# A change to a kernel

A Trainium2 kernel in Tile for eight cores. Each change is traced through the code before it is run; then its result is given, and at the end why.

## The inputs

From the reference program:

~~~python
kernel_name = 'mk_xattn_ffn_d1_seqx_r2_eda8ad'
~~~

The reference program's inputs, by name, type and shape, before any split over the cores:

~~~text
x: bfloat16 [2, 2048, 512]
ctx_1024: bfloat16 [2, 77, 512]
L0_xattn_Wq: bfloat16 [512, 512]
L0_xattn_Wk: bfloat16 [512, 512]
L0_xattn_Wv: bfloat16 [512, 512]
L0_xattn_Wp: bfloat16 [512, 512]
L0_xattn_bp: bfloat16 [512]
L0_xattn_lq1: bfloat16 [16]
L0_xattn_lk1: bfloat16 [16]
L0_xattn_lq2: bfloat16 [16]
L0_xattn_lk2: bfloat16 [16]
L0_xattn_subln_w: bfloat16 [32]
L0_ffn_gate_w: bfloat16 [8, 512]
L0_ffn_w_gate: bfloat16 [8, 2048, 512]
L0_ffn_w_up: bfloat16 [8, 2048, 512]
L0_ffn_w_down: bfloat16 [8, 512, 2048]
~~~

## The kernel

This version passes the check below.

~~~python
import math
import concourse.bass as bass
from concourse import mybir
from concourse.kernels.custom_comms.mesh import (
    tile_mesh_allgather_device,
    tile_mesh_alltoall_device,
    tile_mesh_reducescatter_device,
)
F32 = mybir.dt.float32
BF = mybir.dt.bfloat16
I32 = mybir.dt.int32
I16 = mybir.dt.int16
ALU = mybir.AluOpType
ACTF = mybir.ActivationFunctionType
AX = mybir.AxisListType
GROUPS = [list(range(8))]
LAM_INIT = 0.8 - 0.6 * math.exp(-0.3 * 4)
EPS = 1e-5
C8 = ("core_a", "core_b", "hbm")
def input_shard_spec():
    return {
        "x": (None, C8, None),
        "L0_ffn_w_gate": (C8, None, None),
        "L0_ffn_w_up": (C8, None, None),
        "L0_ffn_w_down": (C8, None, None),
    }
def kernel(tc, ins, outs):
    nc = tc.nc
    out = outs[0]
    with (
        tc.sbuf_pool(name="const", bufs=1) as cp,
        tc.sbuf_pool(name="work", bufs=2) as wp,
        tc.sbuf_pool(name="one", bufs=1) as op,
        tc.psum_pool(name="psum", bufs=3) as pp,
    ):
        Kernel(tc, nc, ins, out, cp, wp, op, pp).run()
class Kernel:
    def __init__(self, tc, nc, ins, out, cp, wp, op, pp):
        self.tc, self.nc, self.ins, self.out = tc, nc, ins, out
        self.cp, self.wp, self.op, self.pp = cp, wp, op, pp
    def big(self, dt=F32, n=1024, name="big"):
        return self.pp.tile([128, n], dt, tag="big", bufs=2, name=name)
    def sm(self, n=512, dt=F32, name="sm"):
        return self.pp.tile([128, n], dt, tag="sm", bufs=2, name=name)
    def rt(self, n=512, dt=F32, name="rt"):
        return self.pp.tile([128, n], dt, tag="rt", bufs=2, name=name)
    def run(self):
        self.nc.scalar.preload_act_table_set("natural_log_exp_and_others")
        self.idx, self.gt, self.xint, self.xnt, self.pt, self.rows, self.vaug = {}, {}, {}, {}, {}, {}, {}
        self.x2 = [[None, None], [None, None]]
        self.xn2 = [None, None]
        self.afft = [None, None]
        self.load()
        self.consts()
        self.ctx_t()
        self.att_q(0)
        self.keys(0)
        self.att_s(0)
        self.prep()
        self.att_o(0)
        self.exchange(0)
        self.consts_route()
        self.route(0)
        self.gather(0)
        self.att_q(1)
        self.keys(1)
        self.att_s(1)
        self.att_o(1)
        self.exchange(1)
        self.route(1)
        self.gather(1)
        self.ffn(0)
        self.ffn(1)
    def load(self):
        nc, cp, ins = self.nc, self.cp, self.ins
        self.xs = [cp.tile([128, 2, 512], BF, name=f"x{b}") for b in range(2)]
        self.ctx = cp.tile([77, 2, 512], BF, name="ctx")
        wall = self.op.tile([128, 4, 4, 512], BF, name="wall", tag="b16", bufs=3)
        self.wt = {n: wall[:, i, :, :] for i, n in enumerate(["Wq", "Wk", "Wv", "Wp"])}
        def ldx(b):
            nc.sync.dma_start(out=self.xs[b][:], in_=ins["x"][b, :, :].rearrange("(p j) d -> p j d", j=2))
        def ldw(n):
            nc.sync.dma_start_transpose(out=self.wt[n], in_=ins["L0_xattn_" + n][:, :])
        nc.scalar.dma_start(out=self.ctx[:], in_=ins["ctx_1024"].rearrange("b k d -> k b d"))
        self.gw = cp.tile([8, 512], BF, name="gw")
        nc.scalar.dma_start(out=self.gw[:], in_=ins["L0_ffn_gate_w"][:, :])
        ldx(0)
        ldw("Wk")
        ldw("Wq")
        ldw("Wv")
        ldx(1)
        self.bp = cp.tile([1, 512], BF, name="bp")
        nc.sync.dma_start(out=self.bp[:], in_=ins["L0_xattn_bp"][:].unsqueeze(0))
        self.lv = cp.tile([1, 4, 16], BF, name="lv")
        for i, n in enumerate(["lq1", "lk1", "lq2", "lk2"]):
            nc.sync.dma_start(out=self.lv[:, i, :], in_=ins["L0_xattn_" + n][:].unsqueeze(0))
        self.sub = cp.tile([1, 32], BF, name="sub")
        nc.sync.dma_start(out=self.sub[:], in_=ins["L0_xattn_subln_w"][:].unsqueeze(0))
        ldw("Wp")
        self.wg = cp.tile([128, 4, 2048], BF, name="wg")
        self.wu = cp.tile([128, 4, 2048], BF, name="wu")
        self.wd = cp.tile([128, 16, 512], BF, name="wd")
        nc.sync.dma_start_transpose(out=self.wg[:], in_=ins["L0_ffn_w_gate"][0, :, :])
        nc.sync.dma_start_transpose(out=self.wu[:], in_=ins["L0_ffn_w_up"][0, :, :])
        nc.sync.dma_start_transpose(out=self.wd[:], in_=ins["L0_ffn_w_down"][0, :, :])
        self.agd = [nc.dram_tensor(f"agd{b}", [1024, 1024], BF) for b in range(2)]
        self.dense = [[nc.dram_tensor(f"dense{b}{h}", [2048, 256], BF) for h in range(2)] for b in range(2)]
        self.zero = cp.tile([128, 512], BF, name="zero")
        nc.gpsimd.memset(self.zero[:], 0.0)
        for b in range(2):
            for h in range(2):
                nc.sync.dma_start(out=self.dense[b][h][:, :].rearrange("(p f) d -> p (f d)", p=128).rearrange("p (g e) -> p g e", e=512),
                                  in_=self.zero[:].unsqueeze(1).broadcast_to([128, 8, 512]))
    def consts(self):
        nc, cp = self.nc, self.cp
        idf = cp.tile([128, 128], BF, name="idf")
        nc.gpsimd.memset(idf[:], 0.0)
        nc.gpsimd.affine_select(out=idf[:], in_=idf[:], compare_op=ALU.not_equal, fill=1.0,
                                base=0, pattern=[[-1, 128]], channel_multiplier=1)
        self.ident = idf
        self.maskk = cp.tile([96, 6], BF, name="maskk")
        nc.gpsimd.memset(self.maskk[:], 1.0)
        nc.gpsimd.affine_select(out=self.maskk[:], in_=self.maskk[:], compare_op=ALU.is_ge, fill=0.0,
                                base=0, pattern=[[-16, 6]], channel_multiplier=1)
        nc.gpsimd.affine_select(out=self.maskk[:], in_=self.maskk[:], compare_op=ALU.is_ge, fill=0.0,
                                base=15, pattern=[[16, 6]], channel_multiplier=-1)
        self.kaug = []
        for b in range(2):
            k = cp.tile([128, 6, 6, 77], BF, name=f"kaug{b}")
            nc.scalar.activation(out=k[96:128, :, :, :].rearrange("p c h k -> p (c h) k")[:, 0:32, :],
                                 in_=idf[96:128, 96:128].unsqueeze(2).broadcast_to([32, 32, 77]),
                                 func=ACTF.Copy, scale=-1.0)
            self.kaug.append(k)
        self.qaug = []
        for b in range(2):
            q = cp.tile([128, 6, 256], BF, name=f"qaug{b}")
            eng = nc.gpsimd
            eng.memset(q[0:96, 5, :], 0.0)
            eng.memset(self.kaug[b][0:96, 5, 0:2, :], 0.0)
            self.qaug.append(q)
        self.ones = cp.tile([128, 128], BF, name="ones")
        nc.gpsimd.memset(self.ones[:], 1.0)
    def consts_route(self):
        nc, cp = self.nc, self.cp
        self.ones1 = cp.tile([128, 128], BF, name="ones1")
        nc.gpsimd.memset(self.ones1[:], 1.0)
        nc.gpsimd.memset(self.ones1[0:1, :], 0.0)
        self.tri = cp.tile([128, 128], BF, name="tri")
        nc.gpsimd.memset(self.tri[:], 1.0)
        nc.gpsimd.affine_select(out=self.tri[:], in_=self.tri[:], compare_op=ALU.is_ge, fill=0.0,
                                base=0, pattern=[[1, 128]], channel_multiplier=-1)
        self.iotap = cp.tile([128, 1], F32, name="iotap")
        nc.gpsimd.iota(self.iotap[:], pattern=[[0, 1]], base=0, channel_multiplier=1,
                       allow_small_or_imprecise_dtypes=True)
        self.iota1 = cp.tile([128, 128], BF, name="iota1")
        nc.gpsimd.iota(self.iota1[:], pattern=[[1, 128]], base=1, channel_multiplier=0,
                       allow_small_or_imprecise_dtypes=True)
        self.k128 = cp.tile([128, 5], F32, name="k128")
        nc.gpsimd.iota(self.k128[:], pattern=[[128, 5]], base=0, channel_multiplier=0,
                       allow_small_or_imprecise_dtypes=True)
        self.lin1 = cp.tile([128, 1], F32, name="lin1")
        nc.gpsimd.tensor_scalar(out=self.lin1[:], in0=self.iotap[:], scalar1=1.0 / 128, scalar2=1.0, op0=ALU.mult, op1=ALU.add)
        self.thr0 = cp.tile([128, 1], I32, name="thr0")
        nc.gpsimd.iota(self.thr0[:], pattern=[[0, 1]], base=127 << 23, channel_multiplier=-(1 << 23))
        w0 = cp.tile([128, 1], I32, name="w0")
        nc.gpsimd.iota(w0[:], pattern=[[0, 1]], base=126 << 23, channel_multiplier=-(1 << 23))
        w0b = cp.tile([128, 1], I32, name="w0b")
        nc.gpsimd.tensor_scalar(out=w0b[:], in0=w0[:], scalar1=0.0, scalar2=None, op0=ALU.max)
        self.wpow = cp.tile([128, 128], BF, name="wpow")
        nc.gpsimd.tensor_scalar(out=self.wpow[:], in0=self.ones[:], scalar1=w0b[:].bitcast(F32), scalar2=None, op0=ALU.mult)
        self.v5 = []
        for b in range(2):
            v = cp.tile([128, 16, 5], BF, name=f"v5{b}")
            nc.gpsimd.iota(v[:, :, 0], pattern=[[128, 16]], base=0, channel_multiplier=0,
                           allow_small_or_imprecise_dtypes=True)
            nc.gpsimd.iota(v[:, :, 1], pattern=[[0, 16]], base=0, channel_multiplier=1,
                           allow_small_or_imprecise_dtypes=True)
            self.v5.append(v)
    def prep(self):
        nc, cp = self.nc, self.cp
        lp = cp.tile([1, 2, 16], F32, name="lp")
        for i in range(2):
            nc.vector.tensor_tensor(out=lp[:, i, :], in0=self.lv[:, 2 * i, :], in1=self.lv[:, 2 * i + 1, :], op=ALU.mult)
        ls = cp.tile([1, 2], F32, name="ls")
        nc.vector.tensor_reduce(out=ls[:], in_=lp[:], axis=AX.X, op=ALU.add)
        nc.scalar.activation(out=ls[:], in_=ls[:], func=ACTF.Exp)
        nl = cp.tile([1, 1], F32, name="nl")
        nc.vector.tensor_tensor(out=nl[:], in0=ls[:, 1:2], in1=ls[:, 0:1], op=ALU.subtract)
        nc.vector.tensor_scalar(out=nl[:], in0=nl[:], scalar1=-LAM_INIT, scalar2=None, op0=ALU.add)
        onesf = cp.tile([1, 128], F32, name="onesf")
        nc.vector.memset(onesf[:], 1.0)
        ps = self.sm()
        nc.tensor.matmul(ps[:, 0:1], lhsT=onesf[:], rhs=nl[:], start=True, stop=True)
        self.neglam = cp.tile([128, 1], F32, name="neglam")
        nc.vector.tensor_copy(out=self.neglam[:], in_=ps[:, 0:1])
        subr = cp.tile([1, 4, 32], F32, name="subr")
        nc.vector.tensor_scalar(out=subr[:], in0=self.sub[:].unsqueeze(1).broadcast_to([1, 4, 32]),
                                scalar1=1.0 - LAM_INIT, scalar2=None, op0=ALU.mult)
        ps = self.sm()
        nc.tensor.matmul(ps[:, 0:1], lhsT=subr[:].rearrange("a b c -> a (b c)"), rhs=onesf[:, 0:1], start=True, stop=True)
        self.subs = cp.tile([128, 1], F32, name="subs")
        nc.vector.tensor_copy(out=self.subs[:], in_=ps[:, 0:1])
        ps = self.sm(dt=BF)
        for d in range(4):
            nc.tensor.transpose(ps[:, d * 8:(d + 1) * 8], self.gw[:, d * 128:(d + 1) * 128], self.ident[0:8, 0:8])
        self.gwt = cp.tile([128, 4, 8], BF, name="gwt")
        nc.vector.tensor_copy(out=self.gwt[:].rearrange("p a b -> p (a b)"), in_=ps[:, 0:32])
    def ctx_t(self):
        nc, cp = self.nc, self.cp
        ctxt = self.ctxt = cp.tile([128, 4, 2, 77], BF, name="ctxt")
        for b in range(2):
            ps = self.sm(dt=BF)
            for d in range(4):
                nc.tensor.transpose(ps[:, d * 80:d * 80 + 77], self.ctx[:, b, d * 128:(d + 1) * 128],
                                    self.ident[0:77, 0:77])
            nc.scalar.copy(out=ctxt[:, :, b, :], in_=ps[:, 0:320].rearrange("p (d k) -> p d k", d=4)[:, :, 0:77])
    def keys(self, b):
        nc = self.nc
        for c in range(6):
            nh = 6 if c < 5 else 2
            rows = nh * 16
            ps = self.sm()
            for d in range(4):
                nc.tensor.matmul(ps[0:rows, 0:77], lhsT=self.wt["Wk"][:, d, c * 96:c * 96 + rows],
                                 rhs=self.ctxt[:, d, b, :], start=d == 0, stop=d == 3)
            src = ps
            eng = nc.vector
            if b == 1 or c == 4:
                src = self.wp.tile([96, 77], BF, name="ks")
                nc.scalar.copy(out=src[0:rows, :], in_=ps[0:rows, 0:77])
                eng = nc.gpsimd
            eng.tensor_tensor(
                out=self.kaug[b][0:rows, c, 0:nh, :],
                in0=src[0:rows, 0:77].unsqueeze(1).broadcast_to([rows, nh, 77]),
                in1=self.maskk[0:rows, 0:nh].unsqueeze(2).broadcast_to([rows, nh, 77]), op=ALU.mult)
    def values(self, b):
        nc = self.nc
        v = self.cp.tile([77, 16, 33], BF, name=f"vaug{b}")
        ps = self.sm()
        for d in range(4):
            nc.tensor.matmul(ps[0:77, :], lhsT=self.ctxt[:, d, b, :], rhs=self.wt["Wv"][:, d, :], start=d == 0, stop=d == 3)
        nc.scalar.copy(out=v[:, :, 0:32], in_=ps[0:77, :].rearrange("p (h d) -> p h d", d=32))
        nc.gpsimd.memset(v[:, :, 32:33], 1.0)
        self.vaug[b] = v
    def layernorm(self, src, dst, name):
        nc, wp = self.nc, self.wp
        st = wp.tile([128, 6], F32, name=name + "st")
        nc.vector.bn_stats(out=st[:], in_=src)
        mv = wp.tile([128, 2], F32, name=name + "mv")
        nc.vector.bn_aggr(out=mv[:], in_=st[:])
        rs = wp.tile([128, 1], F32, name=name + "rs")
        nc.vector.tensor_scalar(out=rs[:], in0=mv[:, 1:2], scalar1=EPS, scalar2=None, op0=ALU.add)
        nc.scalar.activation(out=rs[:], in_=rs[:], func=ACTF.Ln)
        nc.scalar.activation(out=rs[:], in_=rs[:], func=ACTF.Exp, scale=-0.5)
        nc.vector.tensor_scalar(out=dst, in0=src, scalar1=mv[:, 0:1], scalar2=rs[:, 0:1],
                                op0=ALU.subtract, op1=ALU.mult)
    def transpose4(self, src, dst, scale=None, ps=None, act=False):
        nc = self.nc
        if ps is None:
            ps = self.sm(dt=BF)
        for d in range(4):
            nc.tensor.transpose(ps[:, d * 128:(d + 1) * 128], src[:, d * 128:(d + 1) * 128], self.ident[:])
        v = ps[:].rearrange("p (d t) -> p d t", d=4)
        if act:
            nc.scalar.activation(out=dst, in_=v, func=ACTF.Copy, scale=1.0 if scale is None else scale)
        elif scale is None:
            nc.vector.tensor_copy(out=dst, in_=v)
        else:
            nc.vector.tensor_scalar(out=dst, in0=v, scalar1=scale, scalar2=None, op0=ALU.mult)
    def att_q(self, b):
        nc, wp = self.nc, self.wp
        x = self.xs[b]
        xnt = wp.tile([128, 4, 256], BF, name="xnt")
        for j in range(2):
            xn = wp.tile([128, 512], BF, name="xn")
            self.layernorm(x[:, j, :], xn[:], "ln1")
            self.transpose4(xn, xnt[:, :, j * 128:(j + 1) * 128])
        self.xnt[b] = xnt
    def att_s(self, b):
        nc, wp = self.nc, self.wp
        qa, ka, xnt = self.qaug[b], self.kaug[b], self.xnt[b]
        for c in range(6):
            rows = 96 if c < 5 else 32
            ps = self.sm()
            for d in range(4):
                nc.tensor.matmul(ps[0:rows, 0:256], lhsT=self.wt["Wq"][:, d, c * 96:c * 96 + rows],
                                 rhs=xnt[:, d, :], start=d == 0, stop=d == 3)
            nc.scalar.activation(out=qa[0:rows, c, :], in_=ps[0:rows, 0:256], func=ACTF.Copy, scale=0.25)
        for j in range(2):
            mx = wp.tile([128, 32], BF, name="mx")
            for g in range(3):
                ps = self.big()
                for i in range(2):
                    c = 2 * g + i
                    n = 462 if c < 5 else 154
                    nc.tensor.matmul(ps[:, i * 512:i * 512 + n], lhsT=qa[0:96, c, j * 128:(j + 1) * 128],
                                     rhs=ka[0:96, c, :, :].rearrange("p h k -> p (h k)")[:, 0:n], start=True, stop=True)
                if g < 2:
                    nc.vector.tensor_reduce(
                        out=mx[:, g * 12:(g + 1) * 12].rearrange("p (a h) -> p a h", a=2),
                        in_=ps[:].rearrange("p (a f) -> p a f", a=2)[:, :, 0:462].rearrange("p a (h k) -> p a h k", h=6),
                        axis=AX.X, op=ALU.max)
                else:
                    nc.vector.tensor_reduce(out=mx[:, 24:30], in_=ps[:, 0:462].rearrange("p (h k) -> p h k", h=6),
                                            axis=AX.X, op=ALU.max)
                    nc.vector.tensor_reduce(out=mx[:, 30:32], in_=ps[:, 512:512 + 154].rearrange("p (h k) -> p h k", h=2),
                                            axis=AX.X, op=ALU.max)
            if j == 0:
                self.values(b)
            pm = self.sm(dt=BF)
            nc.tensor.transpose(pm[96:128, 0:128], mx[:], self.ident[:])
            nc.scalar.copy(out=qa[96:128, :, j * 128:(j + 1) * 128],
                           in_=pm[96:128, 0:128].unsqueeze(1).broadcast_to([32, 6, 128]))
        pt = self.op.tile([77, 32, 256], BF, name="pt", tag="b16", bufs=3)
        for g in range(8):
            ps = self.big()
            for i in range(4):
                h = 4 * g + i
                c, hh = h // 6, h % 6
                nc.tensor.matmul(ps[0:77, i * 256:(i + 1) * 256], lhsT=ka[:, c, hh, :], rhs=qa[:, c, :],
                                 start=True, stop=True, skip_group_check=True)
            nc.scalar.activation(out=pt[:, 4 * g:4 * g + 4, :].rearrange("p a f -> p (a f)"), in_=ps[0:77, :], func=ACTF.Exp)
        self.pt[b] = pt
    def att_o(self, b):
        nc, wp, cp = self.nc, self.wp, self.cp
        x, pt = self.xs[b], self.pt[b]
        xn2 = cp.tile([128, 2, 512], BF, name=f"xn2_{b}")
        self.xn2[b] = xn2
        xn2t = wp.tile([128, 4, 256], BF, name="xn2t")
        atts = []
        for j in range(2):
            att = wp.tile([128, 512], BF, name="att")
            atts.append(att)
            for half in range(2):
                ps = self.big()
                pv = ps[:].rearrange("p (k f) -> p k f", k=2)[:, :, 0:264].rearrange("p k (h a d) -> p k h a d", h=4, a=2)
                for kk in range(2):
                    for hh in range(4):
                        hv = half * 8 + kk * 4 + hh
                        for a in range(2):
                            o = kk * 512 + (hh * 2 + a) * 33
                            nc.tensor.matmul(ps[:, o:o + 33], lhsT=pt[:, a * 16 + hv, j * 128:(j + 1) * 128],
                                             rhs=self.vaug[b][:, hv, :], start=True, stop=True, skip_group_check=True)
                s1 = pv[:, :, :, 0, 32]
                s2 = pv[:, :, :, 1, 32]
                r2 = wp.tile([128, 2, 4], F32, name="r2")
                nc.vector.reciprocal(out=r2[:], in_=s2)
                cc = wp.tile([128, 2, 4], F32, name="cc")
                nc.vector.scalar_tensor_tensor(out=cc[:], in0=s1, scalar=self.neglam[:, 0:1], in1=r2[:],
                                               op0=ALU.mult, op1=ALU.mult)
                u = wp.tile([128, 2, 4, 32], F32, name="u")
                nc.vector.tensor_tensor(out=u[:], in0=pv[:, :, :, 1, 0:32],
                                        in1=cc[:].unsqueeze(3).broadcast_to([128, 2, 4, 32]), op=ALU.mult)
                nc.vector.tensor_tensor(out=u[:], in0=u[:], in1=pv[:, :, :, 0, 0:32], op=ALU.add)
                sq = wp.tile([128, 8, 32], F32, name="sq", bufs=1)
                uf = u[:].rearrange("p k h d -> p (k h) d")
                nc.scalar.activation(out=sq[:], in_=uf, func=ACTF.Square)
                ms = wp.tile([128, 8], F32, name="ms")
                nc.vector.tensor_reduce(out=ms[:], in_=sq[:], axis=AX.X, op=ALU.add)
                e1 = wp.tile([128, 2, 4], F32, name="e1")
                nc.scalar.activation(out=e1[:], in_=s1, func=ACTF.Square, scale=math.sqrt(EPS))
                nc.vector.scalar_tensor_tensor(out=ms[:], in0=ms[:], scalar=1.0 / 32, in1=e1[:].rearrange("p k h -> p (k h)"),
                                               op0=ALU.mult, op1=ALU.add)
                nc.scalar.activation(out=ms[:], in_=ms[:], func=ACTF.Ln)
                nc.scalar.activation(out=ms[:], in_=ms[:], func=ACTF.Exp, scale=-0.5)
                nc.vector.tensor_tensor(out=att[:, half * 256:(half + 1) * 256].rearrange("p (h d) -> p h d", d=32),
                                        in0=uf, in1=ms[:].unsqueeze(2).broadcast_to([128, 8, 32]), op=ALU.mult)
        for j in range(2):
            attt = wp.tile([128, 4, 128], BF, name="attt")
            self.transpose4(atts[j], attt[:], scale=self.subs[:, 0:1], act=True)
            py = self.sm()
            for d in range(4):
                nc.tensor.matmul(py[:], lhsT=attt[:, d, :], rhs=self.wt["Wp"][:, d, :], start=d == 0, stop=False)
            nc.tensor.matmul(py[:], lhsT=self.ones[0:1, :], rhs=self.bp[:], start=False, stop=True)
            x2 = cp.tile([128, 512], F32, name=f"x2_{b}_{j}")
            nc.vector.tensor_tensor(out=x2[:], in0=py[:], in1=x[:, j, :], op=ALU.add)
            self.x2[b][j] = x2
        for j in range(2):
            self.layernorm(self.x2[b][j][:], xn2[:, j, :], "ln2")
            self.transpose4(xn2[:, j, :], xn2t[:, :, j * 128:(j + 1) * 128], act=True)
        pl = self.sm()
        for j in range(2):
            for d in range(4):
                nc.tensor.matmul(pl[:, j * 8:(j + 1) * 8], lhsT=xn2t[:, d, j * 128:(j + 1) * 128], rhs=self.gwt[:, d, :],
                                 start=d == 0, stop=d == 3, skip_group_check=True)
        lg = pl[:, 0:16].rearrange("p (j e) -> p j e", j=2)
        nm = wp.tile([128, 2], F32, name="nm")
        nc.vector.tensor_reduce(out=nm[:], in_=lg, axis=AX.X, op=ALU.max)
        ex = wp.tile([128, 2, 8], F32, name="ex")
        nc.vector.tensor_tensor(out=ex[:], in0=lg, in1=nm[:].unsqueeze(2).broadcast_to([128, 2, 8]), op=ALU.subtract)
        nc.scalar.activation(out=ex[:], in_=ex[:], func=ACTF.Exp)
        sm = wp.tile([128, 2], F32, name="sme")
        nc.vector.tensor_reduce(out=sm[:], in_=ex[:], axis=AX.X, op=ALU.add)
        nc.vector.reciprocal(out=sm[:], in_=sm[:])
        nc.vector.tensor_tensor(out=ex[:], in0=ex[:], in1=sm[:].unsqueeze(2).broadcast_to([128, 2, 8]), op=ALU.mult)
        sp = wp.tile([128, 2, 8, 3], BF, name="sp")
        nc.vector.tensor_copy(out=sp[:, :, :, 0], in_=ex[:])
        r1 = wp.tile([128, 2, 8], F32, name="r1")
        nc.vector.tensor_tensor(out=r1[:], in0=ex[:], in1=sp[:, :, :, 0], op=ALU.subtract)
        nc.vector.tensor_copy(out=sp[:, :, :, 1], in_=r1[:])
        nc.vector.tensor_tensor(out=sp[:, :, :, 2], in0=r1[:], in1=sp[:, :, :, 1], op=ALU.subtract)
        pa = self.sm(dt=BF)
        for j in range(2):
            nc.tensor.transpose(pa[0:24, j * 128:(j + 1) * 128], sp[:, j, :, :].rearrange("p e s -> p (e s)"), self.ident[:])
        af = cp.tile([24, 256], BF, name=f"afft{b}")
        nc.vector.tensor_copy(out=af[:].rearrange("p (t j) -> p j t", j=2),
                              in_=pa[0:24, 0:256].rearrange("p (j t) -> p j t", j=2))
        self.afft[b] = af
    def exchange(self, b):
        tc, cp = self.tc, self.cp
        rows = cp.tile([3, 8, 256], BF, name=f"rows{b}")
        tile_mesh_alltoall_device(tc, rows[:], self.afft[b][:], "R (S s) t -> S s R t", sizes={"s": 3}, replica_groups=GROUPS)
        tile_mesh_allgather_device(tc, self.agd[b][:, :], self.xn2[b][:].rearrange("p j d -> p (j d)"),
                                   "R p f -> S (R p) f", replica_groups=GROUPS)
        self.rows[b] = rows
    def route(self, b):
        nc, wp, cp = self.nc, self.wp, self.cp
        rows = self.rows[b][:].rearrange("s r t -> s (r t)")
        abc = self.op.tile([128, 2048], F32, name="abc")
        for k in range(4):
            ps = self.rt()
            nc.tensor.matmul(ps[:], lhsT=self.ones[0:3, :], rhs=rows[:, k * 512:(k + 1) * 512], start=True, stop=True)
            if k % 2:
                nc.scalar.copy(out=abc[:, k * 512:(k + 1) * 512], in_=ps[:])
            else:
                nc.vector.tensor_copy(out=abc[:, k * 512:(k + 1) * 512], in_=ps[:])
        pc = self.rt()
        for c in range(16):
            nc.tensor.matmul(pc[:, c * 3:(c + 1) * 3], lhsT=rows[:, c * 128:(c + 1) * 128], rhs=self.ident[0:3, 0:3],
                             start=True, stop=True, skip_group_check=True)
        pcv = pc[:, 0:48].rearrange("p (c s) -> p c s", s=3)
        v5 = self.v5[b]
        nc.vector.tensor_copy(out=v5[:, :, 2:5], in_=pcv)
        acol = wp.tile([128, 16], F32, name="acol")
        nc.vector.tensor_reduce(out=acol[:], in_=pcv, axis=AX.X, op=ALU.add)
        junk = self.op.tile([128, 2, 1024], BF, name="junk")
        lo = None
        t = self.thr0[:].bitcast(F32)
        step = None
        for k in range(4):
            cnt = wp.tile([128, 1], F32, name="cnt")
            nc.vector.tensor_scalar(out=junk[:, 0, :], in0=abc[:, 0:1024], scalar1=t, scalar2=0.0, op0=ALU.is_ge, op1=ALU.add,
                                    accum_out=cnt[:])
            sg = wp.tile([128, 1], F32, name="sgn")
            nc.scalar.activation(out=junk[:, 1, :], in_=abc[:, 1024:2048], func=ACTF.Sign, scale=-1.0, bias=t, accum_out=sg[:])
            if k == 1 or k == 2:
                nst = wp.tile([128, 1], F32, name="step")
                nc.vector.tensor_scalar(out=nst[:], in0=step[:], scalar1=1.0 / 128, scalar2=None, op0=ALU.mult)
                base = wp.tile([128, 1], F32, name="base")
                nc.vector.tensor_scalar(out=base[:], in0=self.iotap[:], scalar1=nst[:, 0:1], scalar2=lo[:, 0:1],
                                        op0=ALU.mult, op1=ALU.add)
            lim = wp.tile([128, 1], F32, name="lim")
            nc.vector.tensor_scalar(out=lim[:], in0=cnt[:], scalar1=2.0, scalar2=1024.0 - 1023.0, op0=ALU.mult, op1=ALU.add)
            val = wp.tile([128, 1], BF, name="val")
            nc.vector.tensor_tensor(out=val[:], in0=sg[:], in1=lim[:], op=ALU.is_le)
            pn = self.rt()
            nc.tensor.matmul(pn[:, 0:1], lhsT=(self.wpow if k == 0 else self.ones1)[:], rhs=val[:], start=True, stop=True)
            if k < 3:
                nt = wp.tile([128, 1], F32, name="thr")
                if k == 0:
                    nc.vector.tensor_tensor(out=nt[:], in0=pn[:, 0:1], in1=self.lin1[:], op=ALU.mult)
                else:
                    nc.vector.tensor_scalar(out=nt[:], in0=pn[:, 0:1], scalar1=step[:, 0:1], scalar2=base[:, 0:1],
                                            op0=ALU.mult, op1=ALU.add)
                t = nt[:, 0:1]
            nlo = wp.tile([128, 1], F32, name="lo")
            if k == 0:
                nc.vector.tensor_copy(out=nlo[:], in_=pn[:, 0:1])
                step = wp.tile([128, 1], F32, name="step")
                nc.vector.tensor_scalar(out=step[:], in0=nlo[:], scalar1=1.0 / 128, scalar2=None, op0=ALU.mult)
            else:
                nc.vector.tensor_scalar(out=nlo[:], in0=pn[:, 0:1], scalar1=step[:, 0:1], scalar2=lo[:, 0:1],
                                        op0=ALU.mult, op1=ALU.add)
                if k < 3:
                    step = nst
            lo = nlo
        mask = wp.tile([128, 16], BF, name="mask")
        nc.vector.tensor_scalar(out=mask[:], in0=acol[:], scalar1=1.0 + 2.0 ** -22, scalar2=lo[:, 0:1], op0=ALU.mult, op1=ALU.is_ge)
        inc = wp.tile([128, 16], F32, name="inc")
        nc.vector.tensor_tensor_scan(out=inc[:], data0=self.ones[:, 0:16], data1=mask[:], initial=0.0,
                                     op0=ALU.mult, op1=ALU.add)
        ee = wp.tile([128, 16], BF, name="ee")
        nc.vector.tensor_tensor(out=ee[:], in0=inc[:], in1=mask[:], op=ALU.subtract)
        pq = self.rt()
        nc.tensor.matmul(pq[:, 0:16], lhsT=self.tri[:], rhs=mask[:], start=True, stop=False)
        nc.tensor.matmul(pq[:, 0:16], lhsT=self.ones[:], rhs=ee[:], start=False, stop=True)
        q = wp.tile([128, 16], F32, name="q")
        nc.vector.tensor_tensor(out=q[:], in0=pq[:, 0:16], in1=mask[:], op=ALU.mult)
        ge = wp.tile([128, 16, 5], BF, name="ge")
        nc.vector.tensor_tensor(out=ge[:], in0=q[:].unsqueeze(2).broadcast_to([128, 16, 5]),
                                in1=self.k128[:].unsqueeze(1).broadcast_to([128, 16, 5]), op=ALU.is_gt)
        ks = wp.tile([128, 16], F32, name="ksum")
        nc.vector.tensor_reduce(out=ks[:], in_=ge[:, :, 1:4], axis=AX.X, op=ALU.add)
        r = wp.tile([128, 16], F32, name="rr")
        nc.vector.scalar_tensor_tensor(out=r[:], in0=ks[:], scalar=-128.0, in1=q[:], op0=ALU.mult, op1=ALU.add)
        ohk = wp.tile([128, 16, 4], BF, name="ohk")
        nc.vector.tensor_tensor(out=ohk[:], in0=ge[:, :, 0:4], in1=ge[:, :, 1:5], op=ALU.subtract)
        vk = wp.tile([128, 16, 4, 5], BF, name="vk")
        nc.vector.tensor_tensor(out=vk[:], in0=ohk[:].unsqueeze(3).broadcast_to([128, 16, 4, 5]),
                                in1=v5[:].unsqueeze(2).broadcast_to([128, 16, 4, 5]), op=ALU.mult)
        pslot = self.rt()
        ohs = wp.tile([128, 16, 128], BF, name="oh", bufs=1)
        for c in range(16):
            nc.vector.tensor_scalar(out=ohs[:, c, :], in0=self.iota1[:], scalar1=r[:, c:c + 1], scalar2=None, op0=ALU.is_equal)
            nc.tensor.matmul(pslot[:, 0:20], lhsT=ohs[:, c, :], rhs=vk[:, c, :, :].rearrange("p k v -> p (k v)"),
                             start=c == 0, stop=c == 15)
        pv = pslot[:, 0:20].rearrange("p (k v) -> p k v", v=5)
        self.idx[b] = cp.tile([128, 4], I32, name=f"idx{b}")
        with nc.allow_low_precision("exact small integers"):
            nc.vector.tensor_reduce(out=self.idx[b][:], in_=pv[:, :, 0:2], axis=AX.X, op=ALU.add)
        self.gt[b] = cp.tile([128, 4], F32, name=f"gt{b}")
        nc.vector.tensor_reduce(out=self.gt[b][:], in_=pv[:, :, 2:5], axis=AX.X, op=ALU.add)
    def gather(self, b):
        nc, wp = self.nc, self.wp
        src = self.agd[b][:, :].rearrange("m (j d) -> (m j) d", j=2)
        self.xint[b] = self.op.tile([128, 4, 512], BF, name="xint", bufs=2)
        for k in range(4):
            xin = wp.tile([128, 512], BF, name="xin", bufs=4)
            nc.gpsimd.indirect_dma_start(out=xin[:], out_offset=None, in_=src,
                                         in_offset=bass.IndirectOffsetOnAxis(ap=self.idx[b][:, k:k + 1], axis=0))
            self.transpose4(xin, self.xint[b][:, :, k * 128:(k + 1) * 128], ps=self.rt(dt=BF))
    def ffn(self, b):
        nc, wp = self.nc, self.wp
        ht = self.op.tile([128, 16, 512], BF, name="ht", tag="b16", bufs=3)
        for i in range(16):
            ps = self.big()
            for w, o in ((self.wg, 0), (self.wu, 512)):
                for d in range(4):
                    nc.tensor.matmul(ps[:, o:o + 512], lhsT=w[:, d, i * 128:(i + 1) * 128], rhs=self.xint[b][:, d, :],
                                     start=d == 0, stop=d == 3)
            sg = wp.tile([128, 512], BF, name="sg", bufs=2)
            nc.scalar.activation(out=sg[:], in_=ps[:, 0:512], func=ACTF.Silu)
            nc.vector.tensor_tensor(out=ht[:, i, :], in0=ps[:, 512:1024], in1=sg[:], op=ALU.mult)
        rcv = self.op.tile([128, 2, 8, 512], BF, name="rcv", tag="b16", bufs=3)
        ev = self.op.tile([128, 2, 8, 512], BF, name="ev", tag="b16", bufs=3)
        for hf in range(2):
            for k in range(4):
                ps = self.sm()
                for i in range(16):
                    nc.tensor.matmul(ps[:, 0:256], lhsT=ht[:, i, k * 128:(k + 1) * 128],
                                     rhs=self.wd[:, i, hf * 256:(hf + 1) * 256], start=i == 0, stop=i == 15)
                y = wp.tile([128, 256], BF, name="y", bufs=2)
                nc.scalar.activation(out=y[:], in_=ps[:, 0:256], func=ACTF.Copy, scale=self.gt[b][:, k:k + 1])
                nc.gpsimd.indirect_dma_start(out=self.dense[b][hf][:, :],
                                             out_offset=bass.IndirectOffsetOnAxis(ap=self.idx[b][:, k:k + 1], axis=0),
                                             in_=y[:], in_offset=None)
            self.combine(b, hf, rcv[:, hf, :, :], ev[:, hf, :, :])
    def combine(self, b, hf, rcv, ev):
        nc, tc = self.nc, self.tc
        tile_mesh_alltoall_device(tc, rcv, self.dense[b][hf][:, :].rearrange("(m j) d -> m (j d)", j=2),
                                  "R (S p) f -> S p R f", replica_groups=GROUPS)
        ps = self.rt()
        for r in range(8):
            nc.tensor.matmul(ps[:], lhsT=self.ident[:], rhs=rcv[:, r, :], start=r == 0, stop=r == 7)
        o = self.op.tile([128, 512], BF, name="o", bufs=2)
        for j in range(2):
            nc.vector.tensor_tensor(out=o[:, j * 256:(j + 1) * 256], in0=ps[:, j * 256:(j + 1) * 256],
                                    in1=self.x2[b][j][:, hf * 256:(hf + 1) * 256], op=ALU.add)
        tile_mesh_allgather_device(tc, ev, o[:], "R p f -> S p R f", replica_groups=GROUPS)
        dst = self.out[b, :, hf * 256:(hf + 1) * 256].rearrange("(r p j) d -> p r j d", r=8, p=128)
        for r in range(8):
            nc.sync.dma_start(out=dst[:, r, :, :], in_=ev[:, r, :].rearrange("p (j d) -> p j d", j=2))
~~~

## The check

Each version is built for the chip and then run in the instruction-level simulator with its race detector on. The run must end, and the outputs must be finite and agree with the reference within bounds. A version can fail by a data race, a semaphore race, a deadlock, NaN or inf, wrong values, a read of memory that it has not written, or a refusal by the build. The simulator fills memory that was never written with NaN and refuses most reads of bytes that still belong to an earlier tile. Tile gives a tile its slot at its first write; tiles of one tag take their slots in the order in which the code first writes them, while other ready work may be reordered; a deadlock over slots is found when the kernel is built.

## Change 1, to the kernel above

~~~diff
--- before.py
+++ after.py
@@ -46,25 +46,30 @@
         return self.pp.tile([128, n], dt, tag="rt", bufs=2, name=name)
     def run(self):
         self.nc.scalar.preload_act_table_set("natural_log_exp_and_others")
-        self.idx, self.gt, self.xint, self.xnt, self.pt, self.rows, self.vaug = {}, {}, {}, {}, {}, {}, {}
+        self.idx, self.gt, self.xint, self.xnt, self.pt, self.rows, self.vaug, self.xn = {}, {}, {}, {}, {}, {}, {}, {}
         self.x2 = [[None, None], [None, None]]
         self.xn2 = [None, None]
         self.afft = [None, None]
         self.load()
-        self.consts()
+        with self.tc.manual_schedule(engines={mybir.EngineType.DVE}):
+            self.consts()
+            self.att_ln(0)
         self.ctx_t()
         self.att_q(0)
         self.keys(0)
         self.att_s(0)
+        self.att_exp(0)
         self.prep()
         self.att_o(0)
         self.exchange(0)
+        self.att_ln(1)
+        self.att_q(1)
+        self.keys(1)
+        self.att_s(1)
+        self.att_exp(1)
         self.consts_route()
         self.route(0)
         self.gather(0)
-        self.att_q(1)
-        self.keys(1)
-        self.att_s(1)
         self.att_o(1)
         self.exchange(1)
         self.route(1)
@@ -106,11 +111,6 @@
         self.agd = [nc.dram_tensor(f"agd{b}", [1024, 1024], BF) for b in range(2)]
         self.dense = [[nc.dram_tensor(f"dense{b}{h}", [2048, 256], BF) for h in range(2)] for b in range(2)]
         self.zero = cp.tile([128, 512], BF, name="zero")
-        nc.gpsimd.memset(self.zero[:], 0.0)
-        for b in range(2):
-            for h in range(2):
-                nc.sync.dma_start(out=self.dense[b][h][:, :].rearrange("(p f) d -> p (f d)", p=128).rearrange("p (g e) -> p g e", e=512),
-                                  in_=self.zero[:].unsqueeze(1).broadcast_to([128, 8, 512]))
     def consts(self):
         nc, cp = self.nc, self.cp
         idf = cp.tile([128, 128], BF, name="idf")
@@ -124,22 +124,25 @@
                                 base=0, pattern=[[-16, 6]], channel_multiplier=1)
         nc.gpsimd.affine_select(out=self.maskk[:], in_=self.maskk[:], compare_op=ALU.is_ge, fill=0.0,
                                 base=15, pattern=[[16, 6]], channel_multiplier=-1)
-        self.kaug = []
+        self.ones = cp.tile([128, 128], BF, name="ones")
+        nc.gpsimd.memset(self.ones[:], 1.0)
+        nc.gpsimd.memset(self.zero[:], 0.0)
         for b in range(2):
-            k = cp.tile([128, 6, 6, 77], BF, name=f"kaug{b}")
-            nc.scalar.activation(out=k[96:128, :, :, :].rearrange("p c h k -> p (c h) k")[:, 0:32, :],
-                                 in_=idf[96:128, 96:128].unsqueeze(2).broadcast_to([32, 32, 77]),
-                                 func=ACTF.Copy, scale=-1.0)
-            self.kaug.append(k)
-        self.qaug = []
+            for h in range(2):
+                nc.sync.dma_start(out=self.dense[b][h][:, :].rearrange("(p f) d -> p (f d)", p=128).rearrange("p (g e) -> p g e", e=512),
+                                  in_=self.zero[:].unsqueeze(1).broadcast_to([128, 8, 512]))
+        self.kaug, self.qaug = [], []
         for b in range(2):
             q = cp.tile([128, 6, 256], BF, name=f"qaug{b}")
-            eng = nc.gpsimd
-            eng.memset(q[0:96, 5, :], 0.0)
-            eng.memset(self.kaug[b][0:96, 5, 0:2, :], 0.0)
+            nc.gpsimd.memset(q[0:96, 5, :], 0.0)
             self.qaug.append(q)
-        self.ones = cp.tile([128, 128], BF, name="ones")
-        nc.gpsimd.memset(self.ones[:], 1.0)
+            k = cp.tile([128, 6, 6, 77], BF, name=f"kaug{b}")
+            nc.gpsimd.memset(k[0:96, 5, 0:2, :], 0.0)
+            (nc.vector if b == 0 else nc.gpsimd).tensor_scalar(
+                out=k[96:128, :, :, :].rearrange("p c h k -> p (c h) k")[:, 0:32, :],
+                in0=idf[96:128, 96:128].unsqueeze(2).broadcast_to([32, 32, 77]),
+                scalar1=-1.0, scalar2=None, op0=ALU.mult)
+            self.kaug.append(k)
     def consts_route(self):
         nc, cp = self.nc, self.cp
         self.ones1 = cp.tile([128, 128], BF, name="ones1")
@@ -219,13 +222,13 @@
         for c in range(6):
             nh = 6 if c < 5 else 2
             rows = nh * 16
-            ps = self.sm()
+            ps = self.ab(b)
             for d in range(4):
                 nc.tensor.matmul(ps[0:rows, 0:77], lhsT=self.wt["Wk"][:, d, c * 96:c * 96 + rows],
                                  rhs=self.ctxt[:, d, b, :], start=d == 0, stop=d == 3)
             src = ps
             eng = nc.vector
-            if b == 1 or c == 4:
+            if b == 1:
                 src = self.wp.tile([96, 77], BF, name="ks")
                 nc.scalar.copy(out=src[0:rows, :], in_=ps[0:rows, 0:77])
                 eng = nc.gpsimd
@@ -236,7 +239,7 @@
     def values(self, b):
         nc = self.nc
         v = self.cp.tile([77, 16, 33], BF, name=f"vaug{b}")
-        ps = self.sm()
+        ps = self.ab(b)
         for d in range(4):
             nc.tensor.matmul(ps[0:77, :], lhsT=self.ctxt[:, d, b, :], rhs=self.wt["Wv"][:, d, :], start=d == 0, stop=d == 3)
         nc.scalar.copy(out=v[:, :, 0:32], in_=ps[0:77, :].rearrange("p (h d) -> p h d", d=32))
@@ -267,50 +270,51 @@
             nc.vector.tensor_copy(out=dst, in_=v)
         else:
             nc.vector.tensor_scalar(out=dst, in0=v, scalar1=scale, scalar2=None, op0=ALU.mult)
+    def ab(self, b, dt=F32):
+        return self.sm(dt=dt) if b == 0 else self.rt(dt=dt)
+    def att_ln(self, b):
+        x = self.xs[b]
+        self.xn[b] = []
+        for j in range(2):
+            xn = self.wp.tile([128, 512], BF, name="xn")
+            self.layernorm(x[:, j, :], xn[:], "ln1")
+            self.xn[b].append(xn)
     def att_q(self, b):
-        nc, wp = self.nc, self.wp
-        x = self.xs[b]
-        xnt = wp.tile([128, 4, 256], BF, name="xnt")
-        for j in range(2):
-            xn = wp.tile([128, 512], BF, name="xn")
-            self.layernorm(x[:, j, :], xn[:], "ln1")
-            self.transpose4(xn, xnt[:, :, j * 128:(j + 1) * 128])
-        self.xnt[b] = xnt
-    def att_s(self, b):
-        nc, wp = self.nc, self.wp
-        qa, ka, xnt = self.qaug[b], self.kaug[b], self.xnt[b]
+        nc, qa = self.nc, self.qaug[b]
+        xnt = self.wp.tile([128, 4, 256], BF, name="xnt")
+        for j in range(2):
+            self.transpose4(self.xn[b][j], xnt[:, :, j * 128:(j + 1) * 128], ps=self.ab(b, BF))
         for c in range(6):
             rows = 96 if c < 5 else 32
-            ps = self.sm()
+            ps = self.ab(b)
             for d in range(4):
                 nc.tensor.matmul(ps[0:rows, 0:256], lhsT=self.wt["Wq"][:, d, c * 96:c * 96 + rows],
                                  rhs=xnt[:, d, :], start=d == 0, stop=d == 3)
-            nc.scalar.activation(out=qa[0:rows, c, :], in_=ps[0:rows, 0:256], func=ACTF.Copy, scale=0.25)
+            if b == 0:
+                nc.scalar.activation(out=qa[0:rows, c, :], in_=ps[0:rows, 0:256], func=ACTF.Copy, scale=0.25)
+            else:
+                nc.vector.tensor_scalar(out=qa[0:rows, c, :], in0=ps[0:rows, 0:256], scalar1=0.25, scalar2=None, op0=ALU.mult)
+    def att_s(self, b):
+        nc, wp = self.nc, self.wp
+        qa, ka = self.qaug[b], self.kaug[b]
         for j in range(2):
             mx = wp.tile([128, 32], BF, name="mx")
-            for g in range(3):
-                ps = self.big()
-                for i in range(2):
-                    c = 2 * g + i
-                    n = 462 if c < 5 else 154
-                    nc.tensor.matmul(ps[:, i * 512:i * 512 + n], lhsT=qa[0:96, c, j * 128:(j + 1) * 128],
-                                     rhs=ka[0:96, c, :, :].rearrange("p h k -> p (h k)")[:, 0:n], start=True, stop=True)
-                if g < 2:
-                    nc.vector.tensor_reduce(
-                        out=mx[:, g * 12:(g + 1) * 12].rearrange("p (a h) -> p a h", a=2),
-                        in_=ps[:].rearrange("p (a f) -> p a f", a=2)[:, :, 0:462].rearrange("p a (h k) -> p a h k", h=6),
-                        axis=AX.X, op=ALU.max)
-                else:
-                    nc.vector.tensor_reduce(out=mx[:, 24:30], in_=ps[:, 0:462].rearrange("p (h k) -> p h k", h=6),
-                                            axis=AX.X, op=ALU.max)
-                    nc.vector.tensor_reduce(out=mx[:, 30:32], in_=ps[:, 512:512 + 154].rearrange("p (h k) -> p h k", h=2),
-                                            axis=AX.X, op=ALU.max)
+            for c in range(6):
+                nh = 6 if c < 5 else 2
+                ps = self.ab(b)
+                nc.tensor.matmul(ps[:, 0:nh * 77], lhsT=qa[0:96, c, j * 128:(j + 1) * 128],
+                                 rhs=ka[0:96, c, 0:nh, :].rearrange("p h k -> p (h k)"), start=True, stop=True)
+                nc.vector.tensor_reduce(out=mx[:, c * 6:c * 6 + nh], in_=ps[:, 0:nh * 77].rearrange("p (h k) -> p h k", h=nh),
+                                        axis=AX.X, op=ALU.max)
             if j == 0:
                 self.values(b)
-            pm = self.sm(dt=BF)
+            pm = self.ab(b, BF)
             nc.tensor.transpose(pm[96:128, 0:128], mx[:], self.ident[:])
             nc.scalar.copy(out=qa[96:128, :, j * 128:(j + 1) * 128],
                            in_=pm[96:128, 0:128].unsqueeze(1).broadcast_to([32, 6, 128]))
+    def att_exp(self, b):
+        nc = self.nc
+        qa, ka = self.qaug[b], self.kaug[b]
         pt = self.op.tile([77, 32, 256], BF, name="pt", tag="b16", bufs=3)
         for g in range(8):
             ps = self.big()
~~~

### Trace

1. Hunks in order.
 - `run`: adds dict `self.xn`, wraps `consts()` and `att_ln(0)` in `manual_schedule(engines={mybir.EngineType.DVE})`, adds `att_exp(0)`, and moves batch 1's attention front part (`att_ln`, `att_q`, `keys`, `att_s`, `att_exp`) ahead of `consts_route`, `route(0)` and `gather(0)`.
 - `load`: the memset of `zero` and four fills of `dense` leave.
 - `consts`: `ones` moves up, the `zero` memset and the fills arrive; `kaug[b][96:128]` is built by `tensor_scalar` on Vector (b=0) or GpSimd (b=1) instead of ScalarE.
 - `keys`, `values`: PSUM from `self.ab(b)`, tag `sm` for b=0 and `rt` for b=1; chunk c=4 of b=0 no longer passes through `ks`.
 - `att_ln`, `att_q`, `att_s`, `att_exp`: the layernorm is split off, the q projection moves into `att_q`, the maximum pass uses one bank per chunk, and the exp pass becomes its own method.

2. New names. `self.xn` is set as the eighth dict, with eight `{}` on the right; `att_ln(b)` fills `self.xn[b]` before `att_q(b)` reads it, for b=0 and b=1. `self.xn2` is another attribute. `ab(self, b, dt=F32)` calls `sm(dt=dt)` or `rt(dt=dt)`; both accept `dt`. `att_q` takes `self.qaug[b]`, made in `consts`. `att_exp` defines `nc, qa, ka` and its unchanged tail uses `ps`, `pt`, `h`, `c`, `hh` and ends with `self.pt[b] = pt`; `wp` is not needed there. `att_q` no longer sets `self.xnt[b]`, and `att_s` no longer reads it. These resolve.

3. `self.zero` is declared in `load` and now written in `consts`. Does a fill read it first? `nc.gpsimd.memset(self.zero[:], 0.0)` precedes the four `dma_start` lines in the code, so the tracked read follows the write. `dense` is next written by the scatter in `ffn`, long after, and that write-after-write pair is on the same DRAM tensor as before. Ordered.

4. `kaug` bytes. Are all read bytes written? Flattened (c h) has 36 entries; the `tensor_scalar` writes 0..31 on partitions 96–127, covering c=0..4 all heads and c=5 heads 0,1. Partitions 0–95: `keys` writes rows 0:96 for c=0..4; for c=5 it writes rows 0:32, heads 0:2, over the memset of `k[0:96, 5, 0:2, :]`. `att_exp` reads `ka[:, c, hh, :]` with h up to 31, so c=5, hh=1 at most. Heads 2..5 of c=5 are never read. The in0 shape is [32,32,77] and the out shape [32,32,77]. Both operands start at partition 96 in SBUF, legal on Vector and GpSimd; -1 times the identity equals the former ScalarE scale (a -0.0 is harmless in a product).

5. `qaug` bytes. The memset covers rows 0:96 of c=5; `att_q` writes rows 0:96 for c 0..4 and 0:32 for c=5. Rows 96:128 are written by the `pm` copy, per j. `att_s` reads only `qa[0:96, ...]`; `att_exp` reads all rows after both j. For b=1 Vector does `scalar1=0.25` from a PSUM input into bf16 SBUF, with one PSUM tensor input: legal.

6. Maximum pass. c=0: `ps[:, 0:462]`, 1848 bytes, within a 2 KiB bank; `mx[:, 0:6]`. c=3: `mx[:, 18:24]`. c=5: 154 columns into `mx[:, 30:32]`. All 32 columns are written before the transpose. The rhs `ka[0:96, c, 0:nh, :]` is contiguous in (h k). Each matmul is its own group with `start=True`, and the reduce reads exactly the columns written. Column order h=6c+hh matches partition 96+h of the one-hot -1 rows, as the flattened (c h) index does. Values agree.

7. `keys(0)`, c=4: Vector now reads `ps[0:96, 0:77]` from PSUM with `maskk` in SBUF. A VectorE instruction may take one tensor input from PSUM, per the Trainium skill's page "PSUM — Partial Sum Buffer"; only in0 is PSUM here. The mask is 0 or 1, so rounding to bf16 at the output gives the same numbers. For b=1, GpSimd reads `ks` in SBUF, never PSUM; that still holds because `b == 1` takes the copy.

8. Does the DVE program order make a cycle? Inside the block Vector gets: `kaug[0]` tensor_scalar (needs `idf` from GpSimd), then `bn_stats`, `bn_aggr`, add, the final `tensor_scalar` for j=0, then j=1. The last of each j waits on ScalarE Ln and Exp, which need only the earlier Vector add. `idf` needs only GpSimd. `x0` comes by `ldx(0)`, which waits on nothing from Vector. Tags `ln1st`, `ln1mv`, `ln1rs` and `xn` have two slots for two trips, so no slot wait occurs inside the block. No cycle. Whether `manual_schedule` accepts `engines=` rests on unprinted builder lines; `mybir` itself is imported.

9. `xn` reuse: `att_ln(1)` j=0 takes the slot of b=0 j=0, freed by the transposes in `att_q(0)`, earlier in the code. `xnt`: two tiles, two slots. `ks`: six tiles in two slots, each freed by its GpSimd multiply. No circular wait.

10. PSUM slots. Tags: `big` 2×2 banks, `sm` 2, `rt` 2, eight in all, unchanged. Could `rt` deadlock now that batch 1 uses it before `route(0)`? Each `ab(1)` tile is filled and evacuated by operations whose inputs come from batch 1 tiles, weights or constants made in `consts`: `xs[1]`, `ctxt`, `Wq`, `Wk`, `Wv`, `ident`, `maskk`. None awaits `route(0)`. In `route`, `pslot` is the only `rt` tile held through the c loop. So first trips alternate slots 0, 1 and proceed. In `att_s`, `values(1)` takes a slot between the reduces and `pm`, each released by one reader.

11. `b16`, three slots: `wall`, `pt0`, `pt1`, then `ht0`, `rcv0`, `ev0`. First-write order is unchanged. `ht0` waits for `wall`, last read by `Wp` matmuls in `att_o(1)`, or for `pt0`; both finish before `ffn(0)` without needing `ht0`. `att_exp(1)` before `route(0)` takes the third slot, free from the start. It closes.

12. Moved `consts_route`: `self.ones` for `wpow` exists since `consts`; `thr0`, `v5` and `lin1` are first read in `route(0)`, after it. `prep` still precedes `att_o(0)`, which reads `neglam` and `subs`. `vaug[b]` is written in `att_s(b)`, before `att_o(b)`.

13. Collectives: `exchange(0)` still precedes `exchange(1)`, and `rows0`, `agd0` feed only `route(0)` and `gather(0)`. The moved work touches none of those buffers. Transposing loads in `load` keep their order. The internals of the mesh helpers are not printed, but their arguments and sequence are identical.

14. Space: no tile is added; all tags and shapes of SBUF tiles remain, so no growth.

15. Weighing: no fault follows from the printed lines. The riskiest new access is the early use of `rt` by batch 1, closed by `return self.sm(dt=dt) if b == 0 else self.rt(dt=dt)` together with inputs independent of `route(0)`. The residue of doubt is the Vector manual schedule, whose order was found acyclic. A pass is expected.

Verdict before the run: it passes the check (chance of passing: 88 in 100).

### Result

The version passed the check.

## Why change 1 passed

A near version read memory that it had not written, or went out of bounds:

~~~text
concourse.bass_interp.WorkerFailure: Worker process crashed during simulation: 1 (exit code 1), 2 (exit code 1), 3 (exit code 1), 4 (exit code 1), 5 (exit code 1), 6 (exit code 1), 7 (exit code 1), 8 (exit code 1)
Worker 1 raised RuntimeError: Attempt to read data for sbuf tensor zero_135 (id: 17) accessed memory that's uninitialized
(The other workers' errors are in this exception's `raised`, and on stderr.)
~~~

From that version to this one:

~~~diff
--- before.py
+++ after.py
@@ -112,8 +112,4 @@
         self.dense = [[nc.dram_tensor(f"dense{b}{h}", [2048, 256], BF) for h in range(2)] for b in range(2)]
         self.zero = cp.tile([128, 512], BF, name="zero")
-        for b in range(2):
-            for h in range(2):
-                nc.sync.dma_start(out=self.dense[b][h][:, :].rearrange("(p f) d -> p (f d)", p=128).rearrange("p (g e) -> p g e", e=512),
-                                  in_=self.zero[:].unsqueeze(1).broadcast_to([128, 8, 512]))
     def consts(self):
         nc, cp = self.nc, self.cp
@@ -132,4 +128,8 @@
         nc.gpsimd.memset(self.ones[:], 1.0)
         nc.gpsimd.memset(self.zero[:], 0.0)
+        for b in range(2):
+            for h in range(2):
+                nc.sync.dma_start(out=self.dense[b][h][:, :].rearrange("(p f) d -> p (f d)", p=128).rearrange("p (g e) -> p g e", e=512),
+                                  in_=self.zero[:].unsqueeze(1).broadcast_to([128, 8, 512]))
         self.kaug, self.qaug = [], []
         for b in range(2):
~~~

The place where this change could most easily have broken is the move of the `zero` memset out of `load`. Tile takes dependencies from the order in which the code writes accesses, so a read placed before its write has nothing to wait for. In the passing version `nc.gpsimd.memset(self.zero[:], 0.0)` stands in `consts`, and the four `nc.sync.dma_start` fills of `self.dense[b][h]` with `in_=self.zero[:].unsqueeze(1)` follow it there, so each fill depends on the memset.

The near version had the same memset in `consts` but left the fills in `load`, which `run` calls first. Its message names that tile: `sbuf tensor zero_135` "accessed memory that's uninitialized". The only lines that differ are the four fills, so the cause is pinned. That such a read fails comes from the message and from the check's text, which lists a read of memory that the version has not written.

The other risks close in the code. Every row and column of `kaug` and `qaug` that is read is written. `mx` gets all 32 columns. Batch 1's `rt` tiles need nothing from `route(0)`. The Vector order inside `manual_schedule` waits only on GpSimd's `idf`, the load of `x0` and ScalarE's Ln and Exp of the same layernorm.

On a chip. No chip run of this version is shown, and a pass in the simulator leaves that open.

The trace in hindsight. Step 3 decided it: it asked whether a fill reads `zero` first and closed on the memset standing before the fills, which is exactly what the near version lacked. Step 11 says "`ht0` waits for `wall`, last read by `Wp` matmuls in `att_o(1)`, or for `pt0`; both finish before `ffn(0)`". That ordering is of the code, not of time; the slot wait enforces it only for the tile whose slot `ht0` takes. Step 8's doubt, whether `manual_schedule` accepts `engines=`, rested on unprinted builder lines, and the pass settles it. Step 13 rested on unprinted mesh helpers. The pass also settles the slots of `rt` and `b16` for the build.

To carry over. When the initialising write of a tile moves to a later method, move every read of that tile after it in the code, since Tile orders a read only behind writes already traced.
